# A change to a kernel

A Trainium2 kernel in raw Bass. Each change is traced through the code before it is run; then its result is given, and at the end why.

## The inputs

From the reference program:

~~~python
kernel_name = 'mk_flamingo_gated_d2_seqx_r4_fb84e5'
~~~

The reference program's inputs, by name, type and shape:

~~~text
x: float32 [16, 100, 512]
ctx_512: float32 [16, 361, 128]
g_xattn: float32 [2]
g_ffn: float32 [2]
L0_xattn_Wq: float32 [2048, 512]
L0_xattn_w_kc_q: float32 [16, 128, 384]
L0_xattn_w_kc_kv: float32 [16, 128, 128]
L0_xattn_W_qr: float32 [16, 384, 64]
L0_xattn_W_kr: float32 [16, 128, 64]
L0_xattn_Wo: float32 [512, 2048]
L0_ffn_w_gate: float32 [2048, 512]
L0_ffn_w_up: float32 [2048, 512]
L0_ffn_w_down: float32 [512, 2048]
L1_xattn_Wq: float32 [512, 512]
L1_xattn_Wkv_expand: float32 [1024, 128]
L1_xattn_Wout: float32 [512, 512]
L1_ffn_Wr: float32 [512, 7]
L1_ffn_br: float32 [7]
L1_ffn_gate_bias: float32 [7]
L1_ffn_Wup: float32 [7, 512, 512]
L1_ffn_bup: float32 [7, 512]
L1_ffn_Wgate: float32 [7, 512, 512]
L1_ffn_bgate: float32 [7, 512]
L1_ffn_Wdown: float32 [7, 512, 512]
L1_ffn_bdown: float32 [7, 512]
L1_ffn_Wsu: float32 [512, 512]
L1_ffn_bsu: float32 [512]
L1_ffn_Wsg: float32 [512, 512]
L1_ffn_bsg: float32 [512]
L1_ffn_Wsd: float32 [512, 512]
L1_ffn_bsd: float32 [512]
~~~

## The kernel

This version passes the check below. Parts that the changes do not touch are left out, as marked.

~~~python
from contextlib import ExitStack
import concourse.bass as bass
from concourse import mybir
from concourse.alu_op_type import AluOpType as ALU
F32 = mybir.dt.float32
F32R = mybir.dt.float32r
BF16 = mybir.dt.bfloat16
I32 = mybir.dt.int32
ACT = mybir.ActivationFunctionType
AX = mybir.AxisListType
B, S, D = 16, 100, 512
L, DC = 361, 128
LE = L + L % 2
KC = D // 128
EPS = 1e-5
H0, DK, CQ, R = 16, 128, 384, 64
PAIRS = H0 // 2
CB = CQ // 128
LC, LCN = 121, 3
HB = B // 2
HT = HB * S
NT = 400
GB = NT // S
W_Q, W_KC, W_R = 0, KC * 256, KC * 256 + 2 * CQ
STEPS = ((0, 0), (0, 1), (0, 2), (1, 2))
W_KR = W_R + len(STEPS) * 2 * R
W_KV = W_KR + DC
W_O = W_KV + 2 * DC
W_ALL = W_O + 2 * D
class Core:
    def __init__(self, nc, ctx):
        self.nc, self.ctx, self.stage_sems = nc, ctx, []
        self.x_all = self.sbuf("residual", [128, B, D])
        self.x = self.x_all[0:S]
        self.ident = self.sbuf("identity", [128, 128])
        self.zero = self.sbuf("zero", [128, 1])
        self.eps = self.sbuf("eps", [128, 1])
        self.gates = self.sbuf("tanh_gates", [128, 4])
        self.mv_all = self.sbuf("mean_var", [128, B, 2])
        self.rstd_all = self.sbuf("rstd", [128, B])
        self.nmr_all = self.sbuf("minus_mean_rstd", [128, B])
        self.stats_all = self.sbuf("bn_stats", [128, B, 6])
        self.std_all = self.sbuf("std", [128, B])
        self.mv, self.rstd, self.nmr, self.stats, self.std = (
            a[0:S] for a in (self.mv_all, self.rstd_all, self.nmr_all, self.stats_all, self.std_all))
        self.wscale, self.winv = self.sbuf("ffn_w_scale", [128, 3]), self.sbuf("ffn_w_inverse", [128, 3])
        self.packed = (range(0, HT // 128), range(HT // 128, PT))
        self.tile_out = [nc.alloc_semaphore(f"x_tile_stored{t}") for t in range(PT)]
        self.rows_in = [nc.alloc_semaphore(f"x_rows_in{g}") for g in range(B // GB)]
        self.ps = ctx.enter_context(nc.psum_tensor("banks", [128, 8, 512], F32))
    def sbuf(self, name, shape, dt=F32, ctx=None, side="left"):
        return (ctx or self.ctx).enter_context(self.nc.sbuf_tensor(name, shape, dt, side=side))
    def load_rows(self, sp, x_next, b):
        sp.wait_ge(self.tile_out[min(b, PT - 1)], 16)
        sp.dma_start(self.x[:, b, :], x_next[b * S:(b + 1) * S, :]).then_inc(self.rows_in[b // GB], 16)
    def spin(self, pe, bank, count):
        for _ in range(count):
            pe.matmul(self.ps[:, bank, 0:128], self.ident[:], self.ident[:], start=True, stop=True)
    def sem(self, name):
        s = self.nc.alloc_semaphore(name)
        self.stage_sems.append(s)
        return s
    def end_stage(self):
        self.nc.clear_and_free_semaphores(self.stage_sems)
        self.stage_sems = []
        self.nc.all_engine_barrier()
class NormSems:
    def __init__(self, core, tag):
        self.bn = core.sem(tag + "_bn")
        self.var = core.sem(tag + "_var")
        self.std = core.sem(tag + "_std")
        self.rstd = core.sem(tag + "_rstd")
def norm_stats_dve(dve, core, s, tiles):
    for t in tiles:
        dve.bn_stats(core.stats[:, t, :], core.x[:, t, :]).then_inc(s.bn, 1)
    for k, t in enumerate(tiles):
        dve.wait_ge(s.bn, k + 1)
        dve.bn_aggr(core.mv[:, t, :], core.stats[:, t, :]).then_inc(s.var, 1)
    norm_rstd_dve(dve, core, s.std, s.rstd, tiles)
def norm_rstd_dve(dve, core, std, rstd, tiles, earlier=0, all_rows=False):
    lo, hi = tiles.start, tiles.stop
    dve.wait_ge(std, earlier + 1)
    rows = slice(0, 128 if all_rows else S)
    mean, v, y = core.mv_all[rows, lo:hi, 0], core.mv_all[rows, lo:hi, 1], core.rstd_all[rows, lo:hi]
    tmp, m = core.std_all[rows, lo:hi], core.nmr_all[rows, lo:hi]
    steps = [
        lambda: dve.reciprocal(y, tmp),
        lambda: dve.tensor_tensor(tmp, y, y, ALU.mult),
        lambda: dve.scalar_tensor_tensor(out=tmp, in0=v, scalar=EPS, in1=tmp, op0=ALU.add, op1=ALU.mult),
        lambda: dve.tensor_scalar(tmp, tmp, -0.5, 1.5, ALU.mult, ALU.add),
        lambda: dve.tensor_tensor(y, y, tmp, ALU.mult),
        lambda: dve.scalar_tensor_tensor(out=m, in0=mean, scalar=-1.0, in1=y,
                                         op0=ALU.mult, op1=ALU.mult),
    ]
    for k, step in enumerate(steps):
        step().then_inc(rstd, 1)
        dve.wait_ge(rstd, earlier * len(steps) + k + 1)
def norm_stats_act(act, core, s, tiles):
    act.wait_ge(s.var, len(tiles))
    act.activation(core.std[:, tiles.start:tiles.stop], core.mv[:, tiles.start:tiles.stop, 1],
                   ACT.Sqrt, bias=core.eps[0:S, 0:1]).then_inc(s.std, 1)
def latent_attention(core, x_in, x_rows, ctx_in, g_x, g_f, w_pack, rope_q, rope_k, w_ffn, w_quant):
    nc, ps = core.nc, core.ps
    tag = "la_"
    RUNS = 2 * PAIRS
    with ExitStack() as own:
        def sb(name, shape, dt=F32):
            return core.sbuf(tag + name, shape, dt, own)
        def sem(name):
            return core.sem(tag + name)
        xth = sb("xn_t_high", [128, KC, HT], F32R)
        xtl = sb("xn_t_low", [128, KC, HT], F32R)
        kvh = sb("kv_t_high", [DC, HB, LE], F32R)
        kvl = sb("kv_t_low", [DC, HB, LE], F32R)
        kv_all = sb("kv_rows", [128, HB, LCN, DC])
        wts = [sb(f"weights{i}", [128, W_ALL]) for i in range(2)]
        wqh, wql = sb("wq_high", [128, KC, 256], F32R), sb("wq_low", [128, KC, 256], F32R)
        wch, wcl = sb("wkc_high", [128, 2 * CQ], F32R), sb("wkc_low", [128, 2 * CQ], F32R)
        mh, ml = sb("wout_high", [DC, 2, D], F32R), sb("wout_low", [DC, 2, D], F32R)
        qh, ql = sb("q_high", [DK, 2, NT], F32R), sb("q_low", [DK, 2, NT], F32R)
        rank = sb("q_rank", [2 * R, NT])
        kh, kl = sb("qk_high", [DC, 2, HT], F32R), sb("qk_low", [DC, 2, HT], F32R)
        prob = sb("probs", [S, 4, LC * LCN])
        probt = sb("probs_t", [LC, 2, LCN, 2, S])
        nmax, sums, rsum = sb("minus_max", [S, 4]), sb("sums", [S, 4]), sb("rsum", [S, 4])
        trig = sb("rope_q", [128, 2, CB, S])
        trigk_all = sb("rope_k", [128, 2, LCN, DC])
        turned_all = sb("kv_turned", [128, 2, LCN, DC])
        kv, trigk, turned = kv_all[0:LC], trigk_all[0:LC], turned_all[0:LC]
        CW = 2 * LCN * DC
        chunks = [(m, lo, min(CW, KC * DI - lo)) for m in range(3) for lo in range(0, KC * DI, CW)]
        CM = len(chunks) // 3
        raw_w = [a[:].rearrange("p i c d -> p (i c d)") for a in (turned_all, trigk_all)]
        wsum, wtot = sb("ffn_abs_sums", [128, 3, CM]), sb("ffn_abs_total", [128, 3])
        ones, rnd = sb("ones", [128, 128]), sb("rounder", [128, 1])
        signs = sb("ffn_signs", [128, CW], BF16)
        FIRST_SUM, EACH_SUM, FIRST_SIGN, EACH_SIGN = 1, 6, PAIRS + 1, 5
        raw_all = wts[1][:, 0:HB * LCN * DC].rearrange("p (b c d) -> p b c d", b=HB, c=LCN)
        CUTS = (3 * 128, 3 * 128 - HT % 128)
        RUN = 2 * CB * NT
        XN_AT = 4 * (HT - CUTS[1])
        with ExitStack() as place:
            roped = core.sbuf(tag + "q_roped", [128, 2, 2, CB, NT], F32, place)
        ctx_all = sb("ctx_parts", [128, 2, RUN], F32R)
        flat = roped[:, :, :, :, :].rearrange("p a b c n -> p (a b c n)")
        xn = [flat[0:S, i * RUN + XN_AT:i * RUN + XN_AT + D] for i in range(2)]
        x_loaded, const_ready = [sem(f"x_loaded{i}") for i in range(3)], sem("const_ready")
        kv_loaded, tab_q, tab_k, gates_in = sem("kv_loaded"), sem("rope_q_in"), sem("rope_k_in"), sem("gates_in")
        gates, ident_zero = sem("gates"), sem("ident_zero")
        x_bn, x_var, x_std, x_rstd = sem("x_bn"), sem("x_var"), sem("x_std"), sem("x_rstd")
        turn, kept, kv_roped = sem("turn"), sem("kept"), sem("kv_roped")
        kv_t, kv_high, kv_low = sem("kv_transposed"), sem("kv_high"), sem("kv_low")
        normed, x_t, x_high, x_low = sem("normed"), sem("x_transposed"), sem("x_high"), sem("x_low")
        w_first, w_in = sem("first_weights_in"), [sem(f"weights_in{i}") for i in range(2)]
        w_high, w_split = sem("weights_high"), sem("weights_split")
        m_psum, m_high, m_low = sem("wout_psum"), sem("wout_high"), sem("wout_low")
        a_psum, a_high, a_low = sem("q_psum"), sem("q_high"), sem("q_low")
        b_psum, b_done, b_add = sem("qbig_psum"), sem("qbig_products"), sem("qbig_roped")
        c_psum, c_done, c_block = sem("rank_psum"), sem("rank_out"), sem("rank_blocks")
        k_psum, k_high, k_low = sem("qk_psum"), sem("qk_high"), sem("qk_low")
        s_psum, s_max, s_exp = sem("scores"), sem("scores_max"), sem("scores_exp")
        s_rec, s_norm = sem("rsum"), sem("probs_normed")
        t_psum, t_out = sem("probs_t_psum"), sem("probs_t_out")
        v_psum, v_high, v_low = sem("ctx_psum"), sem("ctx_high"), sem("ctx_low")
        o_psum, o_add = sem("out_psum"), sem("out_added")
        f_in, f_last = [sem(f"x_tile_in{i}") for i in range(3)], sem("x_last_tiles_in")
        f_psum, f_add = sem("x_tile_turned"), sem("x_tile_added")
        q_in = [sem(f"ffn_weights_in{i}") for i in range(2)]
# ... lines 169 to 266 left out
        with nc.Block() as block:
# ... lines 268 to 402 left out
            def _(pe):
# ... lines 404 to 644 left out
                core.spin(pe, V_BANK, 36)
                for t in range(GB):
                    turn_x(t)
                    core.spin(pe, V_BANK, 2)
# ... lines 649 to 651 left out
                for t in range(GB, HB):
                    turn_x(t)
                    core.spin(pe, V_BANK, 3)
# ... lines 655 to 808 left out
            def _(dve):
# ... lines 810 to 873 left out
                def scale():
# ... lines 875 to 878 left out
                    dve.reciprocal(core.winv[:], core.wscale[:]).then_inc(q_inv, 1)
# ... lines 880 to 896 left out
                def pair(n):
# ... lines 898 to 939 left out
                    for s in slots(n):
# ... lines 941 to 944 left out
                        if 1 <= s < ITEMS + 1:
                            j = s - 1
                            dve.wait_ge(s_exp, n * ITEMS + j + 1)
                            dve.reciprocal(rsum[:, j % 4:j % 4 + 1], sums[:, j % 4:j % 4 + 1]).then_inc(s_rec, 1)
# ... lines 949 to 1023 left out
W_COUNT = float(DI * D)
# ... lines 1025 to 1028 left out
def quantised_ffn(core, w_quant, x_next, shared, w_att, ctx_in):
# ... lines 1030 to 1032 left out
    with ExitStack() as own:
# ... lines 1034 to 1073 left out
        with nc.Block() as block:
            @block.sync
            def _(sp):
                sp.dma_start(wq[:, GATE, :], w_quant[GATE]).then_inc(loaded[GATE], 16)
                sp.dma_start(wq[:, UP, :], w_quant[UP]).then_inc(loaded[UP], 16)
                sp.dma_start(wq[:, DOWN, :], w_quant[DOWN]).then_inc(loaded[DOWN], 16)
                wa.load(sp, w_att, ctx_in)
                for t in range(PT):
                    sp.wait_ge(o_add, t + 1)
                    n = rows_of_tile(t)
                    sp.dma_start(x_next[t * 128:t * 128 + n, :], core.x_all[0:n, t, :]).then_inc(core.tile_out[t], 16)
                    if t:
                        core.load_rows(sp, x_next, t - 1)
            @block.gpsimd
            def _(pool):
                pool.memset(rnd[:], ROUND).then_inc(consts, 1)
                pool.tensor_copy(identb[:], core.ident[:]).then_inc(consts, 1)
                def norm(t):
                    n = rows_of_tile(t)
                    pool.wait_ge(rstd, 6 if t < core.packed[1][0] else 12)
                    if t >= XB:
                        pool.wait_ge(n_q, t - XB + 1)
                    pool.tensor_scalar(xn[0:n, t % XB, :], core.x_all[0:n, t, :], core.rstd_all[0:n, t:t + 1],
                                       core.nmr_all[0:n, t:t + 1], ALU.mult, ALU.add).then_inc(n_done, 1)
                for t in range(FIRST):
                    norm(t)
                for t in range(FIRST, PT):
                    n = rows_of_tile(t)
                    norm(t)
                    pool.wait_ge(n_inv, t + 1)
                    pool.tensor_scalar(xn[0:n, t % XB, :], xn[0:n, t % XB, :], xinv[0:n, t:t + 1], ROUND,
                                       ALU.mult, ALU.add).then_inc(n_mul, 1)
                wa.split(pool, core.zero)
            @block.tensor
            def _(pe):
                def turn_x(t):
                    n = rows_of_tile(t)
                    pe.wait_ge(n_q, t + 1)
                    if t >= FIRST:
                        if t >= FIRST + 1:
                            pe.wait_ge(o_add, t - FIRST)
                        pe.wait_ge(x_done, t - 1)
                    elif t >= 2:
                        pe.wait_ge(x_done, t - 1)
                    for k in range(KC):
                        mm = pe.transpose(psx(t)[:, k, :], xq[0:n, t % 2, k * 128:(k + 1) * 128], identb[0:n, 0:n])
                    mm.then_inc(x_t, 1)
                def widen(t, blocks):
                    n = rows_of_tile(t)
                    if 0 in blocks:
                        pe.wait_ge(x_done, t + 1)
                    for c in blocks:
                        for m, bank, psum, read in ((GATE, 0, g_psum, g_out), (UP, 2, u_psum, u_out)):
                            if t == 0 and c == 0:
                                pe.wait_ge(loaded[m], 16)
                            if t * NC + c >= 2:
                                pe.wait_ge(read, t * NC + c - 1)
                            for k in range(KC):
                                mm = pe.matmul(ps[0:n, bank + c % 2, :], xqt[:, k, cols(t)],
                                               wq[:, m, k * DI + c * 512:k * DI + (c + 1) * 512],
                                               start=(k == 0), stop=(k == KC - 1))
                            mm.then_inc(psum, 1)
                def turn(t):
                    n = rows_of_tile(t)
                    pe.wait_ge(h_q, t + 1)
                    for half in range(2):
                        if t:
                            pe.wait_ge(t_out, t * 2 + half - 1)
                        for k in range(IC // 2):
                            i = half * (IC // 2) + k
                            mm = pe.transpose(pst(half, n)[:, k, :], hq[0:n, t % 2, i * 128:(i + 1) * 128],
                                              identb[0:n, 0:n])
                        mm.then_inc(t_psum, 1)
                def narrow(t):
                    n = rows_of_tile(t)
                    if t == 0:
                        pe.wait_ge(loaded[DOWN], 16)
                    if t >= 2:
                        pe.wait_ge(o_add, t - 1)
                    pe.wait_ge(x_done, min(PT, t + FIRST))
                    pe.wait_ge(t_out, t * 2 + 2)
                    for i in range(IC):
                        mm = pe.matmul(ps[0:n, 6 + t % 2, :], hqt[:, t % 2, i, 0:n], wq[:, DOWN, i * D:(i + 1) * D],
                                       start=(i == 0), stop=(i == IC - 1))
                    mm.then_inc(o_psum, 1)
                core.spin(pe, 0, 18)
                pe.wait_ge(consts, 2)
                for t in range(FIRST):
                    turn_x(t)
                for t in range(PT):
                    widen(t, range(NC - 1))
                    if t:
                        turn(t - 1)
                        if t + FIRST - 1 < PT:
                            turn_x(t + FIRST - 1)
                    widen(t, range(NC - 1, NC))
                    if t:
                        narrow(t - 1)
                turn(PT - 1)
                narrow(PT - 1)
            @block.scalar
            def _(act):
                def root(lo, hi, earlier):
                    if earlier:
                        act.wait_ge(var, earlier)
                    act.activation(core.std_all[:, lo:hi], core.mv_all[:, lo:hi, 1], ACT.Sqrt,
                                   bias=core.eps[:, 0:1]).then_inc(std, 1)
                def x_turned(t):
                    act.wait_ge(x_t, t + 1)
                    act.copy(xqt[:, :, cols(t)], psx(t)).then_inc(x_done, 1)
                def widen(t, c):
                    n = rows_of_tile(t)
                    act.wait_ge(g_psum, t * NC + c + 1)
                    if t >= 2:
                        act.wait_ge(h_q, t - 1)
                    act.activation(h[0:n, t % 2, c * 512:(c + 1) * 512], ps[0:n, c % 2, :], ACT.Silu,
                                   scale=gscale[0:n, t:t + 1]).then_inc(g_out, 1)
                def turn(t):
                    n = rows_of_tile(t)
                    for half in range(2):
                        act.wait_ge(t_psum, t * 2 + half + 1)
                        if t >= 2:
                            act.wait_ge(o_psum, t - 1)
                        act.copy(hqt[:, t % 2, half * (IC // 2):(half + 1) * (IC // 2), 0:n], pst(half, n)).then_inc(t_out, 1)
                def scaled(t):
                    n, par = rows_of_tile(t), t % 2
                    act.wait_ge(h_small, t * 3 + 2)
                    act.activation(h[0:n, par, :], h[0:n, par, :], ACT.Identity, bias=rnd[0:n, 0:1],
                                   scale=hinv[0:n, par:par + 1]).then_inc(h_mul, 1)
                lo = core.packed[1][0]
                root(0, lo, 0)
                act.wait_ge(consts, 2)
                for t in range(FIRST):
                    n = rows_of_tile(t)
                    act.wait_ge(n_inv, t + 1)
                    act.activation(xn[0:n, t % XB, :], xn[0:n, t % XB, :], ACT.Identity, bias=rnd[0:n, 0:1],
                                   scale=xinv[0:n, t:t + 1]).then_inc(n_mul, 1)
                    if t:
                        x_turned(t - 1)
                root(lo, PT, PT - lo)
                x_turned(FIRST - 1)
                for t in range(PT):
                    act.wait_ge(scales, 2 * t + 2)
                    for c in range(NC - 1):
                        widen(t, c)
                    if t:
                        turn(t - 1)
                        if t + FIRST - 1 < PT:
                            x_turned(t + FIRST - 1)
                    widen(t, NC - 1)
                    scaled(t)
                turn(PT - 1)
            @block.vector
            def _(dve):
                def x_scales(t):
                    n = rows_of_tile(t)
                    k = slice(t, t + 1)
                    dve.wait_ge(n_done, t + 1)
                    dve.tensor_reduce(xmax[0:n, k], xn[0:n, t % XB, :], AX.X, ALU.max,
                                      apply_absolute_value=True).then_inc(n_max, 1)
                    dve.wait_ge(n_max, t + 1)
                    dve.tensor_scalar(xscale[0:n, k], xmax[0:n, k], 1.0 / 127.0, EPS,
                                      ALU.mult, ALU.add).then_inc(n_scale, 1)
                    dve.wait_ge(n_scale, t + 1)
                    dve.reciprocal(xinv[0:n, k], xscale[0:n, k]).then_inc(n_inv, 1)
                    dve.tensor_scalar(gscale[0:n, k], xscale[0:n, k], core.wscale[0:n, GATE:GATE + 1], None,
                                      ALU.mult).then_inc(scales, 1)
                    dve.tensor_scalar(uscale[0:n, k], xscale[0:n, k], core.wscale[0:n, UP:UP + 1], None,
# ... lines 1242 to 1260 left out
                def h_scales(t):
# ... lines 1262 to 1269 left out
                    dve.reciprocal(hinv[0:n, k], hscale[0:n, k]).then_inc(h_small, 1)
# ... lines 1271 to 1357 left out
def causal_attention(core, wa, x_next):
    nc, ps = core.nc, core.ps
    tag = "ca_"
    with ExitStack() as own:
# ... lines 1362 to 1414 left out
        with nc.Block() as block:
# ... lines 1416 to 1453 left out
                        if t < min(B, (piece[0] + 1) * GB + 2):
                            norm(t)
                    if 1 <= s <= ITEMS:
                        normalise(s - 1)
            @block.tensor
            def _(pe):
                def front(g, k, n):
                    kind, i = FRONT[k]
                    bank = front_bank(n)
                    if n >= 2:
                        kind2, i2 = FRONT[(n - 2) % NF]
                        pe.wait_ge(*reader(kind2, (n - 2) // NF, i2))
                    if kind == "x":
                        t = g * GB + i
                        pe.wait_ge(normed, t + 1)
                        for c in range(KC):
                            mm = pe.transpose(ps[:, bank, c * S:(c + 1) * S], xn[:, t % 2, c * 128:(c + 1) * 128],
                                              core.ident[0:S, 0:S])
                        mm.then_inc(x_t, 1)
                    elif kind == "k":
                        pe.wait_ge(l_out, g + 1)
                        pe.matmul(ps[:, bank, 0:NT], w[:, A_K + i * 128:A_K + (i + 1) * 128],
                                  latt[:, g * GB:(g + 1) * GB, :].rearrange("p b s -> p (b s)"),
                                  start=True, stop=True).then_inc(k_psum, 1)
                    elif kind == "q":
                        pe.wait_ge(x_low, (g + 1) * GB)
                        for c in range(KC):
                            for j, (a, x) in enumerate(((wa.qh, xth), (wa.qh, xtl), (wa.ql, xth))):
                                mm = pe.matmul(ps[:, bank, 0:NT], a[:, c, i * 128:(i + 1) * 128], x[:, c, :],
                                               start=(c == 0 and j == 0), stop=(c == KC - 1 and j == 2))
                        mm.then_inc(q_psum, 1)
                    else:
                        pe.matmul(ps[0:S, bank, :], latt[:, g * GB + i, :], w[:, A_V:A_ALL],
                                  start=True, stop=True).then_inc(v_psum, 1)
                def scores(j):
                    b, c = j // KC, j % KC
                    g = b // GB
                    pe.wait_ge(q_out, g * KC + c + 1)
                    pe.wait_ge(k_out, 2 * (g * KC + c + 1))
                    if j >= 2:
                        pe.wait_ge(s_sub, j - 1)
                    for r in range(2):
                        half = slice(r * 64, (r + 1) * 64)
                        pe.matmul(ps[0:S, score_banks(j), 0:2 * S][:, r, :], qt[half, g % 2, c, b % GB * S:(b % GB + 1) * S],
                                  kt[half, g % 2, c, b % GB, :, :].rearrange("p h s -> p (h s)"),
                                  start=True, stop=False)
                    for r in range(2):
                        mm = pe.matmul(ps[0:S, score_banks(j), 0:2 * S][:, r, :], identb[:], maskb[:].rearrange("p h s -> p (h s)"),
                                       start=False, stop=True)
                    mm.then_inc(s_psum, 1)
                def turn(j):
                    pe.wait_ge(s_norm, j + 1)
                    if j >= 1:
                        pe.wait_ge(t_out, j)
                    for h in range(HPB):
                        mm = pe.transpose(ps[0:S, T_BANK, h * S:(h + 1) * S], p[:, j % PR, h * S:(h + 1) * S],
                                          core.ident[0:S, 0:S])
                    mm.then_inc(t_psum, 1)
                def mix(b):
                    pe.wait_ge(t_out, (b + 1) * KC)
                    pe.wait_ge(v_out, b + 1)
                    if b >= 1:
                        pe.wait_ge(o_add, b)
                    for c in range(KC):
                        for h in range(HPB):
                            hp = slice(h * HD, (h + 1) * HD)
                            at = c * 128 + h * HD
                            mm = pe.matmul(ps[hp, M_BANK, c * S:(c + 1) * S], v[:, b % VR, at:at + HD],
                                      pt[:, b % 2, c, h * S:(h + 1) * S], start=True, stop=True)
                    mm.then_inc(m_psum, 1)
                def out(b):
                    pe.wait_ge(m_low, b + 1)
                    for c in range(KC):
                        for k, (a, m) in enumerate(((oh, wa.oh), (oh, wa.ol), (ol, wa.oh))):
                            mm = pe.matmul(ps[0:S, O_BANK, :], a[:, b % 2, c, :], m[:, c, :],
                                           start=(c == 0 and k == 0), stop=(c == KC - 1 and k == 2))
                    mm.then_inc(o_psum, 1)
                for g in range(GROUPS):
                    for t in range(GB):
                        mm = pe.transpose(ps[:, g, t * S:(t + 1) * S], lat[:, g * GB + t, :], core.ident[0:S, 0:S])
                    mm.then_inc(l_t, 1)
                core.spin(pe, 7, 12)
                pe.wait_ge(consts, 7)
                for k in range(NF):
                    front(0, k, k)
                pe.wait_ge(l_out, GROUPS)
                for s in range(SLOTS):
                    if s < ITEMS:
                        scores(s)
                    if 0 <= s - TURN_AT < ITEMS:
                        turn(s - TURN_AT)
                    if s >= MIX_AT and (s - MIX_AT) % KC == 0 and (s - MIX_AT) // KC < B:
                        mix((s - MIX_AT) // KC)
                    piece = front_at(s)
                    if piece:
                        front(piece[0], piece[1], NF + s)
                    if s >= OUT_AT and (s - OUT_AT) % KC == 0 and (s - OUT_AT) // KC < B:
                        out((s - OUT_AT) // KC)
            @block.scalar
            def _(act):
                def front(g, k, n):
                    kind, i = FRONT[k]
                    bank = front_bank(n)
                    if kind == "x":
                        t = g * GB + i
                        act.wait_ge(x_t, t + 1)
                        if g:
                            act.wait_ge(q_psum, g * KC)
                        act.copy(xth[:, :, i * S:(i + 1) * S],
                                 ps[:, bank, 0:KC * S].rearrange("p (c s) -> p c s", c=KC)).then_inc(x_high, 1)
                    elif kind == "k":
                        act.wait_ge(k_psum, g * KC + i + 1)
                        if g >= 2:
                            act.wait_ge(s_psum, (g - 1) * GB * KC)
                        for h in range(2):
                            act.activation(kt[:, g % 2, i, :, h, :],
                                           ps[:, bank, 0:NT].rearrange("p (b s) -> p b s", b=GB), ACT.Copy,
                                           scale=even[:, h:h + 1]).then_inc(k_out, 1)
                    elif kind == "q":
                        act.wait_ge(q_psum, g * KC + i + 1)
                        if g >= 2:
                            act.wait_ge(s_psum, (g - 1) * GB * KC)
                        act.activation(qt[:, g % 2, i, :], ps[:, bank, 0:NT], ACT.Copy,
                                       scale=float(HD) ** -0.5).then_inc(q_out, 1)
                    else:
                        b = g * GB + i
                        act.wait_ge(v_psum, b + 1)
                        if b >= VR:
                            act.wait_ge(m_psum, b - VR + 1)
                        act.copy(v[:, b % VR, :], ps[0:S, bank, :]).then_inc(v_out, 1)
                def turn(j):
                    b, c = j // KC, j % KC
                    act.wait_ge(t_psum, j + 1)
                    if b >= 2:
                        act.wait_ge(m_psum, b - 1)
                    act.copy(pt[:, b % 2, c, :], ps[0:S, T_BANK, 0:NT]).then_inc(t_out, 1)
                def exp(j):
                    act.wait_ge(s_sub, j + 1)
                    act.activation(p[:, j % PR, :], p[:, j % PR, :], ACT.Exp).then_inc(s_exp, 1)
                def high(b):
                    act.wait_ge(m_psum, b + 1)
                    if b >= 2:
                        act.wait_ge(o_psum, b - 1)
                    act.activation(oh[:, b % 2].rearrange("p c s -> p (c s)"), ps[:, M_BANK, 0:KC * S], ACT.Copy,
                                   scale=core.gates[:, 1:2]).then_inc(m_high, 1)
                def root(lo, hi):
                    act.wait_ge(var, hi)
                    act.activation(core.std[:, lo:hi], core.mv[:, lo:hi, 1], ACT.Sqrt,
                                   bias=core.eps[0:S, 0:1]).then_inc(std, 1)
                root(0, LATE)
                act.wait_ge(consts, 7)
                for g in range(GROUPS):
                    act.wait_ge(l_t, g + 1)
                    act.copy(latt[:, g * GB:(g + 1) * GB, :].rearrange("p b s -> p (b s)"),
                             ps[:, g, 0:NT]).then_inc(l_out, 1)
                for k in range(NF):
                    front(0, k, k)
                for s in range(SLOTS):
                    piece = front_at(s - 1) if s else None
                    if piece:
                        front(piece[0], piece[1], NF + s - 1)
                    if 0 <= s - TURN_AT < ITEMS:
                        turn(s - TURN_AT)
                    if s < ITEMS:
# ... lines 1618 to 1623 left out
            def _(dve):
# ... lines 1625 to 1644 left out
                def sums(j):
# ... lines 1646 to 1651 left out
                    dve.reciprocal(rs[:, j % 4, :], sm[:, j % 4, :]).then_inc(s_rec, 1)
# ... lines 1653 to 1752 left out
def expert_ffn(core, w_exp, b_exp, b_down, w_router, b_router, order, tokens, out):
# ... lines 1754 to 1756 left out
    table = nc.dram_tensor("slot_table", (BT * RT, 2), I32).ap()
    with ExitStack() as own:
# ... lines 1759 to 1792 left out
        before, ones = sb("before", [S, S]), sb("ones", [S, 128])
# ... lines 1794 to 1800 left out
        owner, owner_i = sb("owner", [128, RB]), sb("owner_index", [128, RB], I32)
        past, mine = sb("past", [128, RB, E]), sb("mine", [128, RB, E])
        slot, col = sb("slot", [S, B, 2]), sb("column", [S, B, 2])
        row = sb("table_row", [S, B, 2], I32)
        entry = sb("entry", [S, B, 2, 2], I32)
        tab = sb("slots", [128, RT, 2], I32)
# ... lines 1807 to 1871 left out
        with nc.Block() as block:
# ... lines 1873 to 2048 left out
            def _(dve):
# ... lines 2050 to 2146 left out
                def weigh():
                    dve.wait_ge(r_exp, 1)
                    step(dve.tensor_reduce(top[:], hit[:], AX.X, ALU.add))
                    step(dve.reciprocal(top[:], top[:]))
# ... lines 2151 to 2165 left out
                def place():
# ... lines 2167 to 2191 left out
                    step(dve.tensor_scalar(pair_at[:], pair_at[:], float(BN), None, ALU.mult))
# ... lines 2193 to 2195 left out
                    step(dve.tensor_scalar(odd_at[:], odd_at[:], float(BT), float(NP * BN), ALU.mult, ALU.add))
                    yield
                    step(dve.scalar_tensor_tensor(out=odd_at[:], in0=pairs[:], scalar=-float(BN), in1=odd_at[:],
                                                  op0=ALU.mult, op1=ALU.add))
                    yield
                    step(dve.tensor_scalar(pair_rows[:], pairs[:], float(BN), -0.5, ALU.mult, ALU.add))
                    yield
                    step(dve.tensor_scalar(shift[:], odd_end[:, E - 1:E], float(BT), None, ALU.mult))
# ... lines 2204 to 2238 left out
                    step(dve.tensor_scalar(col[:], col[:], float(1 - RT * BT), None, ALU.mult))
                    yield
                    step(dve.scalar_tensor_tensor(out=slot[:], in0=slot[:], scalar=float(RT), in1=col[:],
# ... lines 2242 to 2249 left out
                def own():
# ... lines 2251 to 2281 left out
                    dve.tensor_scalar(owner[:], owner[:], float(E - 1), None, ALU.min).then_inc(owners, 1)
                    dve.wait_ge(owners, 1)
                    dve.tensor_copy(owner_i[:], owner[:]).then_inc(owners, 1)
                    step(dve.tensor_scalar(past[:], seq[:, 0:E].unsqueeze(1).to_broadcast(blocks_e), -1.0, float(E),
# ... lines 2286 to 2441 left out
            def _(pe):
# ... lines 2443 to 2512 left out
                            if c == 0:
                                pe.wait_ge(u_low, pairs_before(j) * KC + k + 1)
                            for i, (a, x) in enumerate(passes):
                                mm = pe.matmul(gateb(c, n), mat((wh, wl)[a], GATE)[:, k, cs], (uh, ul)[x][:, k, :],
                                               start=(k == 0 and i == 0), stop=(k == KC - 1 and i == 2))
                        mm.then_inc(g_psum, 1)
                        if (j, c) == (0, 1):
                            rank()
                        if j in BIAS_AT:
                            down_bias(8 * BIAS_AT.index(j) + c)
                def down(j):
                    pair = is_pair(j)
                    if pair:
                        pe.wait_ge(w_low[DOWN], version_of(j) + 1)
                    else:
                        pe.wait_ge(s_in[DOWN], 16 * (singles_before(j) + 1))
                    pe.wait_ge(g_silu, (j + 1) * KC)
                    for t in range(tiles_of(j)):
                        for k in range(KC):
                            if not pair:
                                pe.wait_ge(g_mul, j * KC + k + 1)
                                mm = pe.matmul(ps[:, 4, :], gs[:, k, :], mat(raw_s, DOWN)[:, k, :],
                                               start=(k == 0), stop=(k == KC - 1))
                                continue
                            if t == 0:
                                pe.wait_ge(g_low, pairs_before(j) * KC + k + 1)
                            for i, (a, x) in enumerate(passes):
                                mm = pe.matmul(ps[:, 4 + t, :], (gh, gl)[x][:, k, t * BT:(t + 1) * BT],
                                               mat((wh, wl)[a], DOWN)[:, k, :],
                                               start=(k == 0 and i == 0), stop=(k == KC - 1 and i == 2))
                        mm.then_inc(d_psum, 1)
                def turn_probs(half):
                    if half == 0:
                        pe.wait_ge(pg_split, 3)
                        pe.wait_ge(xb_low, 2)
                    else:
                        pe.wait_ge(pg_out, 2)
                    for t in range(8 * half, 8 * half + 8):
                        mm = pe.transpose(ps[0:PGW, 2 + t // 4 % 2, t % 4 * S:(t % 4 + 1) * S],
                                          pgr[:, t, :].bitcast(F32), core.ident[0:S, 0:S])
                        if t % 4 == 3:
                            mm.then_inc(pg_t, 1)
                def down_bias(t):
                    pe.wait_ge(pg_out, t // 4 + 1)
                    if t % 8 == 0:
                        pe.wait_ge(bias_split, 2)
                        pe.wait_ge(xb_low, BIAS_AT[t // 8] + 2)
                    if t % 8 >= 2:
                        pe.wait_ge(b_add, t - 1)
                    pe.matmul(ps[0:S, 2 + t % 2, :], pgt[:, t, :], bdr[:], start=True, stop=True).then_inc(b_psum, 1)
                def turn_x(t):
                    pe.wait_ge(normed[t % 2], t // 2 + 1)
                    if t >= 4:
                        pe.wait_ge(x_out[t % 2], (t - 4) // 2 + 1)
                    for k in range(KC):
                        mm = pe.transpose(ps[:, t % 4, k * S:(k + 1) * S], xn(t)[:, k * 128:(k + 1) * 128],
                                          core.ident[0:S, 0:S])
                    mm.then_inc(x_t, 1)
                def route(g):
                    for k in range(2):
                        pe.wait_ge(x_out[k], 2 * (g + 1))
                    if g >= 2:
                        pe.wait_ge(lt_out, g - 1)
                    for k in range(KC):
                        mm = pe.matmul(ps[0:EA, 4 + g % 2, 0:NT], wr[:, k, :], xt[:, g % 2, k, :],
                                       start=(k == 0), stop=(k == KC - 1))
                    mm.then_inc(x_routed, 1)
                def turn_logits(g):
                    pe.wait_ge(lt_out, g + 1)
                    for i in range(GB):
                        t = g * GB + i
                        mm = pe.transpose(ps[0:S, 6, t * EA:(t + 1) * EA], lt[g // 2][:, g % 2, i * S:(i + 1) * S],
                                          core.ident[0:EA, 0:EA])
                    if g == GROUPS - 1:
                        mm.then_inc(lg_done, 1)
                def rank():
                    pe.wait_ge(consts, 5)
                    pe.wait_ge(chosen, 1)
                    flat = both[:].rearrange("p b e -> p (b e)")
                    pe.matmul(ps[0:S, 6, 0:B * E], before[:], flat, start=True, stop=True)
                    pe.matmul(ps[:, 6, B * E:2 * B * E], ones[:], flat, start=True, stop=True).then_inc(ranked, 1)
                core.spin(pe, 7, 20)
                for t in range(B):
                    turn_x(t)
                    if t == GB:
                        pe.wait_ge(small_in, 80)
                    if t % GB == 1 and t > GB:
                        route(t // GB - 1)
                for k in range(2):
                    pe.wait_ge(x_out[k], B // 2)
                turn(0)
                route(GROUPS - 1)
                up(0)
                turn(1)
                for j in range(BLOCKS):
                    gate(j)
                    if j == 0:
                        pe.wait_ge(moved, 2)
                    if j + 1 < BLOCKS:
                        up(j + 1)
                    if j == 0:
                        turn_probs(1)
                    down(j)
                    if j + 2 < BLOCKS:
                        turn(j + 2)
TILES = SH_TILES + RT
def build(nc, x, x_rows, ctx_rows, latents, g_xattn, g_ffn, w_pack, rope_q, rope_k, w_ffn, w_att,
          w_exp, b_exp, b_down, w_router, b_router, order, tokens, out):
    with ExitStack() as ctx:
        core = Core(nc, ctx)
        w_quant = nc.dram_tensor("ffn_signs", (3, 128, KC * DI), BF16).ap()
        x_next = nc.dram_tensor("x_tokens_next", (B * S, D), F32).ap()
        latent_attention(core, x, x_rows, ctx_rows, g_xattn, g_ffn, w_pack, rope_q, rope_k, w_ffn, w_quant)
        core.end_stage()
        with ExitStack() as shared:
            wa = quantised_ffn(core, w_quant, x_next, shared, w_att, latents)
            core.end_stage()
            causal_attention(core, wa, x_next)
            core.end_stage()
        expert_ffn(core, w_exp, b_exp, b_down, w_router, b_router, order, tokens, out)
def rope_tables(np, length, dim):
    inv = np.float32(1.0) / np.float32(10000.0) ** (np.arange(0, dim, 2, dtype=np.float32) / np.float32(dim))
    f = np.arange(length, dtype=np.float32)[:, None] * inv[None, :].astype(np.float32)
    return (np.repeat(np.sin(f), 2, axis=-1).astype(np.float32),
            np.repeat(np.cos(f), 2, axis=-1).astype(np.float32))
def layouts(np, inputs):
    a = {k: np.asarray(v) for k, v in inputs.items()}
    arrays = {k: np.ascontiguousarray(a[k]) for k in ("g_xattn", "g_ffn")}
    def rows128(v):
        full = np.zeros((128,) + v.shape[1:], np.float32)
        full[:v.shape[0]] = v
        return full
    arrays["x"] = rows128(a["x"].transpose(1, 0, 2))
    arrays["x_rows"] = np.ascontiguousarray(a["x"].reshape(B * S, D))
    arrays["latents"] = rows128(a["ctx_512"][:, :S].transpose(1, 0, 2))
    c = np.zeros((B, LCN * LC, DC), np.float32)
    c[:, :L] = a["ctx_512"]
    c = c.reshape(2, HB, LCN, LC, DC).transpose(0, 3, 1, 2, 4)
    arrays["ctx_rows"] = np.stack([rows128(half) for half in c], 0)
    wq = a["L0_xattn_Wq"].reshape(PAIRS, 256, KC, 128).transpose(0, 3, 2, 1).reshape(PAIRS, 128, -1)
    wr = a["L0_xattn_W_qr"]
    near = np.arange(CQ).reshape(2, CQ // 2)
    mixed = np.concatenate([near[0, :128], near[1, :128], near[0, 128:], near[1, 128:]])
    kc = a["L0_xattn_w_kc_q"][:, :, mixed].reshape(PAIRS, 2, DK, CQ).transpose(0, 2, 1, 3).reshape(PAIRS, 128, -1)
    wr = np.stack([wr[:, mixed], np.roll(wr, -(CQ // 2), axis=1)[:, mixed]], 0).reshape(2, PAIRS, 2, CB, 128, R)
    wr = np.stack([wr[v, :, :, c] for v, c in STEPS], 0).transpose(1, 3, 0, 2, 4).reshape(PAIRS, 128, -1)
    kr = a["L0_xattn_W_kr"].reshape(PAIRS, 2, DC, R).transpose(0, 1, 3, 2).reshape(PAIRS, 2 * R, DC)
    kv = a["L0_xattn_w_kc_kv"].reshape(PAIRS, 2, DK, DC).transpose(0, 2, 1, 3).reshape(PAIRS, 128, -1)
    wo = a["L0_xattn_Wo"].T.reshape(PAIRS, 2, DK, D).transpose(0, 2, 1, 3).reshape(PAIRS, 128, -1)
    arrays["w_pack"] = np.ascontiguousarray(np.concatenate([wq, kc, wr, kr, kv, wo], axis=2))
    sin, cos = rope_tables(np, S, CQ)
    sin = np.roll(sin, -(CQ // 2), axis=1)
    sin[:, CQ // 2:] *= -1
    arrays["rope_q"] = np.ascontiguousarray(
        np.stack([cos, sin], 0)[:, :, mixed].reshape(2, S, CB, 128).transpose(3, 0, 2, 1))
    sin, cos = rope_tables(np, L, DC)
    sin[:, :DC // 2] *= -1
    t = np.zeros((2, LCN * LC, DC), np.float32)
    t[:, :L] = np.stack([cos, sin], 0)
    arrays["rope_k"] = rows128(t.reshape(2, LCN, LC, DC).transpose(2, 0, 1, 3))
    gate, up, down = (a["L0_ffn_w_" + k].T for k in ("gate", "up", "down"))
    arrays["w_ffn"] = np.ascontiguousarray(np.stack(
        [w.reshape(-1, 128, w.shape[1]).transpose(1, 0, 2).reshape(128, -1) for w in (gate, up, down)], 0))
# ... lines 2676 to 2706 left out
~~~

## The check

Each version is built for the chip and then run in the instruction-level simulator with its race detector on. The run must end, and the outputs must be finite and agree with the reference within bounds. A version can fail by a data race, a semaphore race, a deadlock, NaN or inf, wrong values, a read of memory that it has not written, or a refusal by the build. The simulator fills memory that was never written with NaN and refuses most reads of bytes that still belong to an earlier tile. The race detector takes semaphore waits and drains, with what follows from them, as order. Queue order serves between TensorE's matmuls and transposes, except in the row-tile case below; on another engine it does not order a compute instruction's write after an earlier compute instruction's read, whatever the distance. It also counts as data races, when nothing orders them, two engines on one PSUM bank and 32-partition quadrant, reads included; two matmuls from different row tiles of one tiling mode into one bank and quadrant; and two Pool instructions in which different Q7 cores both read or both write the same 16 partitions, the cores being counted from each operand's start partition. A wait on an engine's compute instruction covers its earlier compute instructions. Most reads of SBUF or PSUM bytes last written under another tensor's name are refused, padding included.

## Change 1, to the kernel above

~~~diff
--- before.py
+++ after.py
@@ -84,7 +84,8 @@
     mean, v, y = core.mv_all[rows, lo:hi, 0], core.mv_all[rows, lo:hi, 1], core.rstd_all[rows, lo:hi]
     tmp, m = core.std_all[rows, lo:hi], core.nmr_all[rows, lo:hi]
     steps = [
-        lambda: dve.reciprocal(y, tmp),
+        lambda: dve.tensor_scalar(y.bitcast(I32), v.bitcast(I32), 1, None, ALU.logical_shift_right),
+        lambda: dve.tensor_scalar(y.bitcast(I32), y.bitcast(I32), -1.0, float(0x5f3759df), ALU.mult, ALU.add),
         lambda: dve.tensor_tensor(tmp, y, y, ALU.mult),
         lambda: dve.scalar_tensor_tensor(out=tmp, in0=v, scalar=EPS, in1=tmp, op0=ALU.add, op1=ALU.mult),
         lambda: dve.tensor_scalar(tmp, tmp, -0.5, 1.5, ALU.mult, ALU.add),
~~~

### Trace

1. Hunk, one place, in `norm_rstd_dve`. The entry `dve.reciprocal(y, tmp)` goes. Two entries come in: a logical shift right by 1 of `v` into `y`, both viewed as I32, then `y = y * -1.0 + 0x5f3759df` in I32 view. The list `steps` grows from 6 to 7. Touched: `rstd_all`, `mv_all`, indirectly `std_all` and `nmr_all`, and the semaphore passed as `rstd`, which now counts 7 per call. No shape, bank or space changes.

2. Legality of the new operands. `y` and `v` are 4-byte SBUF views, so an I32 view keeps the element size and alignment. `v` has a step of 2 elements, which a same-width view leaves alone. The shift is a bit-vector op; the Trainium skill's page on DVE scalar operands says that logical shifts are exact on the 32-bit lane and a 4-byte value passes as raw bits. The second line is arithmetic on int32 data and so runs through fp32. Nothing printed in the helper forbids either one.

3. Does the second line give a usable number? For v = 1.0 the bits are 0x3f800000, shifted 0x1fc00000. Negated and added to 0x5f3759df this gives 0x3f7759df, about 0.966. The fp32 path rounds to a granule of 64 or so in the last bits, a relative error near 1e-5. One Newton step follows: 0.966 * (1.5 - 0.5 * 0.933) is about 0.998. The result is finite and off by up to about 0.17 percent. Whether the bound on the outputs tolerates that is not printed; this is a possible value fault.

4. Ordering inside the helper. Each step increments `rstd` and then waits for `earlier * len(steps) + k + 1`. First call: 1, 2, ... 7. Second call with `earlier=1`: 8 ... 14. The length is taken from the list, so the chain on the Vector engine stays closed: shift, magic, square, and so on each see the previous result. `tmp` still holds the root from ScalarE when step 3 overwrites it; `dve.wait_ge(std, earlier + 1)` orders that write after the activation.

5. Which step now writes what? 1: y shift. 2: y magic. 3: tmp = y*y. 4: tmp times (v + EPS). 5: tmp = 1.5 - 0.5 tmp. 6: final y. 7: m, that is `nmr_all`. Before, final y was count 5 and m was count 6.

6. Do the consumers count from `len(steps)` too? In `quantised_ffn` the Pool queue has `pool.wait_ge(rstd, 6 if t < core.packed[1][0] else 12)`, literals. HT = 800, so `packed[1][0]` = 800 // 128 = 6. PT = 13 would follow from 1600 rows, though its line is left out.

7. First trip, t = 0, n = 128. Pool waits for 6, which step 6 supplies. It then reads `core.rstd_all[0:n, 0:1]`, complete, and `core.nmr_all[0:n, 0:1]`, which step 7 writes with increment 7. Is anything else ordering step 7 before this read? The wait at 6 covers only DVE instructions up to step 6. The DVE itself passes its wait for 6 and issues step 7 at the same moment Pool starts. `consts`, `n_done` and `n_q` are later or unrelated for t = 0. The read and the write of `nmr_all` column 0 are unordered.

8. Middle trip, t = 6: the wait is for 12, which is step 5 of the second call (7 + 5). Final y comes at 13 and m at 14. By that wait alone, Pool's reads of `rstd_all[:, 6:7]` and `nmr_all[:, 6:7]` are both unordered against those writes. The last tile, t = 12, uses the same threshold; earlier Pool waits on `n_inv` there concern DVE work for earlier tiles, and the lines placing that work beside the second call are left out.

9. Can the literals cause a hang? No: 7 and 14 exceed 6 and 12, so every printed wait is met. Consumers of `x_rstd` in `latent_attention` and of the norm in `causal_attention` are in left-out lines, so their thresholds are not known here.

10. Semaphore race? Only DVE increments `rstd`, each increment followed by its own wait, so the counts are unambiguous.

11. Weighing. Certain on every schedule: the Pool read of `nmr_all` at count 6 against the DVE write at count 7. The coarser inverse root is only a possible value failure, visible at the end of the run, after the detector meets the unordered pair. The forecast is a data race on `nmr_all` in the second stage, if not on a similar literal earlier.

Verdict before the run: it fails with a data race (chance of passing: 3 in 100).

### Result

The version failed with a data race.

~~~text
RaceCondition: Single-core race (core 0)
READ(minus_mean_rstd) without proper synchronization with prior op WRITE(minus_mean_rstd) which is DVE instruction #15, but this READ is only synchronized with DVE instructions through #14.
Prior Instruction I-9719 : DVE TensorScalarPtr wait:S[la_x_rstd]>=6 out=[dt.float32@minus_mean_rstd_set:[[16, 100], [1, 4]]] in=[dt.float32@mean_var_set:[[32, 100], [2, 4]], -1, dt.float32@rstd_set:[[16, 100], [1, 4]]] op0=AluOpType.mult reverse0=False op1=AluOpType.mult reverse1=False apply_transpose=False is_tensor_scalar_addr=False is_scalar_tensor_tensor=True is_tensor_tensor_scan=False negate_second_output=False  update:S[la_x_rstd]++1
Current Instruction I-7300 : ACT Activation wait:S[la_x_rstd]>=6 out=[dt.float32@la_q_roped_set+1792:[[4800, 100], [1, 512]]] in=[dt.float32@residual_set:[[8192, 100], [1, 512]], dt.float32@minus_mean_rstd_set:[[16, 100], [1, 1]], dt.float32@rstd_set:[[16, 100], [1, 1]], 0] func=ActivationFunctionType.Identity  update:S[la_normed]++1
~~~

## Trying a fix

Step 7's off-by-one, here in the first stage: Activation I-7300 waits for `la_x_rstd` >= 6, covering DVE instruction #14, while I-9719, now seventh, writes `minus_mean_rstd` as #15. Six counts in the helper cure every literal consumer; step 3's coarse seed also needs a second Newton pass.

~~~diff
--- before.py
+++ after.py
@@ -85,10 +85,9 @@
     tmp, m = core.std_all[rows, lo:hi], core.nmr_all[rows, lo:hi]
     steps = [
-        lambda: dve.tensor_scalar(y.bitcast(I32), v.bitcast(I32), 1, None, ALU.logical_shift_right),
-        lambda: dve.tensor_scalar(y.bitcast(I32), y.bitcast(I32), -1.0, float(0x5f3759df), ALU.mult, ALU.add),
-        lambda: dve.tensor_tensor(tmp, y, y, ALU.mult),
-        lambda: dve.scalar_tensor_tensor(out=tmp, in0=v, scalar=EPS, in1=tmp, op0=ALU.add, op1=ALU.mult),
-        lambda: dve.tensor_scalar(tmp, tmp, -0.5, 1.5, ALU.mult, ALU.add),
-        lambda: dve.tensor_tensor(y, y, tmp, ALU.mult),
+        lambda: dve.tensor_scalar(y.bitcast(I32), v.bitcast(I32), -0.5, float(0x5f3759df), ALU.mult, ALU.add),
+        lambda: dve.scalar_tensor_tensor(out=m, in0=tmp, scalar=-1.0, in1=y, op0=ALU.mult, op1=ALU.mult),
+        lambda: dve.scalar_tensor_tensor(out=y, in0=m, scalar=2.0, in1=y, op0=ALU.add, op1=ALU.mult),
+        lambda: dve.scalar_tensor_tensor(out=m, in0=tmp, scalar=-1.0, in1=y, op0=ALU.mult, op1=ALU.mult),
+        lambda: dve.scalar_tensor_tensor(out=y, in0=m, scalar=2.0, in1=y, op0=ALU.add, op1=ALU.mult),
         lambda: dve.scalar_tensor_tensor(out=m, in0=mean, scalar=-1.0, in1=y,
                                          op0=ALU.mult, op1=ALU.mult),
~~~

One arithmetic line makes the bit-level seed, so `m` is final at count 6 and at 12 again. Two Newton passes against ScalarE's root in `tmp` bring a seed error of about 3.5 percent to about 2e-6. `m` serves as scratch, in columns whose consumers wait for the sixth count or for later DVE work. The remaining risks are the int32 conversion, a variance near EPS, and the root's own error, which is no longer corrected from `v`. Chance of passing: 82 in 100.

The patched version produced NaN or inf.

~~~text
NonfiniteError: rstd has 28 nonfinite elements, 3.125%
~~~

### A second try, on top of the first

The first race did not show again: the run now stops at the values in `rstd`. 28 elements at 3.125% make 896, or 128 rows times the 7 tiles of the second packed half, so `all_rows` is likely set there. The 28 match 128 - S: rows 100 to 127 of one column, which are likely padding with variance 0. There the seed from `v` is `0x5f3759df` as bits, about 1.3e19, because `v` lacks EPS. Times the root of EPS that is about 4e16; the first pass gives about -5e35 and the second overflows. The old `dve.reciprocal(y, tmp)` stayed finite because the root includes EPS. The bit-level seed therefore has to come from `tmp`: a negated exponent, with a constant for an inverse instead of an inverse root.

~~~diff
--- before.py
+++ after.py
@@ -85,5 +85,5 @@
     tmp, m = core.std_all[rows, lo:hi], core.nmr_all[rows, lo:hi]
     steps = [
-        lambda: dve.tensor_scalar(y.bitcast(I32), v.bitcast(I32), -0.5, float(0x5f3759df), ALU.mult, ALU.add),
+        lambda: dve.tensor_scalar(y.bitcast(I32), tmp.bitcast(I32), -1.0, float(0x7ef311c7), ALU.mult, ALU.add),
         lambda: dve.scalar_tensor_tensor(out=m, in0=tmp, scalar=-1.0, in1=y, op0=ALU.mult, op1=ALU.mult),
         lambda: dve.scalar_tensor_tensor(out=y, in0=m, scalar=2.0, in1=y, op0=ALU.add, op1=ALU.mult),
~~~

With variance 0 the root is about 0.0032 and the seed near 316, so both passes stay finite. The seed is within about 5.1 percent of the inverse for any normal root, and two Newton passes leave under 1e-5. The six counts and every wait are unchanged, and `tmp` is already ordered by the `std` wait. What remains is whether that error moves a rounding or a routing choice beyond the bounds. Chance of passing: 84 in 100.

The patched version passed the check.

The run confirms the six counts and the seed from `tmp` in the simulator, not on a chip. The patch cures both faults, but gives up the shift, the seed from `v` and `v`'s correction of the root. "also needs a second Newton pass" is unproven: no run tried one pass. `all_rows` and zero-variance padding are guesses at left-out lines. The first try's "about 2e-6" holds only where the variance is large against EPS, since its seed lacks EPS. "has to come from `tmp`" is too strong: a seed from `v` + EPS would be bounded by EPS as well, though no run tried it. Pool's literals 6 and 12 remain fragile.

## Why change 1 failed

A wait covers the increments that it counts and what is ordered before them, not a later increment: the message has the read ordered only after DVE instructions through #14, and the write is #15. Before the change `m` was the sixth and last entry, so a wait for 6, or for 12 on the second call, covered it. The helper's own waits follow `len(steps)`; consumers' literals do not.

A second fault lay in the seed. A bit-level inverse root taken from `v` is not bounded by EPS, while ScalarE's root is. At variance 0 the original change overflows by the same arithmetic: the square of the seed is about 1.7e38, times EPS about 1.7e33, and the last product with the seed leaves the fp32 range. A Newton pass converges only from a seed near enough to the answer.

A chip would be exposed to the race too. The Trainium skill's overview page says that engines run in parallel and synchronise only through semaphores, so ScalarE could use an old bias.

The trace in hindsight. The forecast was right. Steps 5 to 7 decided it and hold; the reader that failed first is on ScalarE in the first stage, which step 9 left open and step 11 allowed for with "a similar literal earlier". The Pool reader in `quantised_ffn` is exposed by the same arithmetic if the left-out Vector lines there call the same helper; the run stopped before it.

Step 3 says "The result is finite" after trying v = 1.0 alone; at variance 0 it is not. Its 0.17 percent is no bound near EPS either, since the seed lacks EPS and the Newton pass includes it: at a variance equal to EPS the result is about 37 percent off. Step 11's view of the seed as only coarser misses that, and a value fault need not wait for "the end of the run": the first patch was stopped at `rstd`, an inner tensor. Step 8's "both unordered" rests partly on left-out Vector lines. Step 10 also assumes that unseen code adds no other increment.

Whether the bounds tolerate step 3's 0.17 percent stays unsettled: the patched version has two passes.

To carry over. When an entry is added to a list whose every item increments a semaphore, recount every consumer that waits on a literal, on all engines, against the increment of the last value it reads. Waits derived from `len(steps)` inside the helper do not protect those consumers. Try a new seed at the smallest input as well, here a variance of 0, where EPS alone keeps the inverse finite.
